# A change to a kernel

A Trainium2 kernel in raw Bass. Each change is traced through the code before it is run; then its result is given, and at the end why.

## The kernel

This version passes the check below. Parts that the changes do not touch are left out, as marked.

~~~python
import math
from contextlib import ExitStack
import concourse.bass as bass
from concourse import mybir
F32 = mybir.dt.float32
BF16 = mybir.dt.bfloat16
I32 = mybir.dt.int32
F32R = mybir.dt.float32r
ALU = mybir.AluOpType
ACT = mybir.ActivationFunctionType
AX = mybir.AxisListType
ds = bass.ds
P = 128
B, T, D = 2, 1024, 512
TOK = B * T
KD = D // P
CH = 512
NCH = TOK // CH
NT = TOK // P
HD = 16
VD = 2 * HD
NH = D // VD
# ... lines 23 to 29 left out
FROWS = SROWS + 2
HALF = P // 2
STACK_LOADS = 2 * (len(Q_PART) + len(K_PART))
KT = T // P
QC = T // CH
QPC = CH // P
HEADS = B * NH
SBUF_ALIGN = 32
GT = 2
GROUPS = FT // GT
# ... lines 40 to 45 stand in the diff
MASKED = -1e30
ZERO_POINT = 128.0
PRING = 4
RING = 4
# ... lines 50 to 53 left out
PART_BUFFERS = 3
# ... lines 55 to 58 left out
        self.name, self.k_dims, self.v_dims, self.causal = name, k_dims, v_dims, causal
# ... lines 60 to 62 left out
        tiles = list(range(self.q_tiles + self.k_tiles))
# ... lines 64 to 76 left out
        later = [x[1] for x in self.items[self.items.index(("shift", 0)):] if x[0] == "unit"]
# ... lines 78 to 118 left out
        for _ in range(HEADS):
# ... lines 120 to 147 left out
L0 = Layer("l0", D, D, False, "VUQWWPRSUWRQVQVVWRQRUUQWUUURRQWQURSQWWXURUVRQWUVRQVQWWRVRQSWWQVSPTTRVSWWWVQR",
           24, (4, 3))
L1 = Layer("l1", D // 4, D // 4, True, "PVRWSQVTQRVUVRWWWUUQRVQWRURWXQRUQUVWRUQVWUVURQRQWTQVRVUWWWQUV",
           20, (3, 2))
class Area:
    def __init__(self, ctx, nc, name, size):
        self.nc, self.name = nc, name
        self.offset = -(-nc.sbuf_base // SBUF_ALIGN) * SBUF_ALIGN
        self.whole = ctx.enter_context(nc.sbuf_tensor(name, [P, size], F32))
    def taken_by(self, user, shape, dtype, at=0):
        return self.nc.alloc_sbuf_tensor_at(f"{self.name}_{user}", shape, dtype, offset=self.offset + 4 * at)
class Split:
    def __init__(self, hi, lo):
        self.hi, self.lo = hi, lo
    def __getitem__(self, at):
        return Split(self.hi[at], self.lo[at])
def product(pe, out, terms, start=True, stop=True):
    passes = [x for lhs, rhs in terms for x in ((lhs.hi, rhs.hi), (lhs.hi, rhs.lo), (lhs.lo, rhs.hi))]
    for i, (lhs, rhs) in enumerate(passes):
        last = pe.matmul(out, lhs, rhs, start=start and i == 0, stop=stop and i == len(passes) - 1)
    return last
# ... lines 169 to 176 stand in the diff
    first_load = xT_d is not None
    attn = attn_area.whole
    with ExitStack() as ctx:
        sb = lambda n, s, d: ctx.enter_context(nc.sbuf_tensor(f"{L.name}_{n}", s, d))
        ps = lambda n, s, d: ctx.enter_context(nc.psum_tensor(f"{L.name}_{n}", s, d))
        sem = lambda n: ctx.enter_context(nc.semaphore(f"{L.name}_{n}"))
# ... lines 183 to 189 stand in the diff
        part = [[sb(f"part{r}{i}", [P, CH], F32R) for i in range(PARTS)] for r in range(PART_BUFFERS)]
        q = [early_q] + [xT.hi[:, 2 * (i % 2):2 * (i % 2) + 2, (i // 2) * T:(i // 2 + 1) * T] for i in range(PAIR_RING)]
# ... lines 192 to 214 left out
        stored = [sem(f"stored{r}") for r in range(PART_BUFFERS)]
# ... lines 216 to 218 left out
        scored, exped, masked, summed, out_copied = (sem("scored"), sem("exped"), sem("masked"), sem("summed"),
                                                     sem("out_copied"))
# ... lines 221 to 227 stand in the diff
            jobs += [(x_stage[:, i, 0:CH], xT[:, i, 0:CH], None) for i in range(KD)]
        qk_jobs = len(jobs)
# ... lines 230 to 319 left out
        def _(pool):
# ... lines 321 to 326 left out
            if first_load:
                for c in range(1, NCH):
                    pool.wait_ge(x_in[c], 16)
                    for i in range(KD):
                        at = (slice(None), i, slice(c * CH, (c + 1) * CH))
# ... lines 332 to 337 stand in the diff
                        off = L.steps[s][2]
                        part = prob[(n * S + s) % PRING][:, :, off:off + P]
# ... lines 340 to 350 stand in the diff
                if L.bank_at[item] >= RING:
                    pe.wait_ge(freed, L.bank_at[item] - RING + 1)
# ... lines 353 to 570 left out
def tile_pipeline(engine, *stages, written_out=WRITTEN_OUT):
    def step(i, par, live=lambda t: True):
        for lag, f in stages:
            if live(i - lag):
                f(i - lag, (par - lag) % 2)
    for i in range(written_out):
        step(i, i % 2, lambda t: t >= 0)
    if written_out < NT:
        with engine.Fori(0, (NT - written_out) // 2, 1) as j:
            for par in range(2):
# ... lines 581 to 642 stand in the diff
                dve.tensor_tensor(normed_T[par].lo[:, :, :], p_nT[:, par, :, :], normed_T[par].hi[:, :, :],
                                  ALU.subtract).then_inc(turned_lo, 1)
            def rest_of_y(t, par):
# ... lines 646 to 725 stand in the diff
        converted = pool.tensor_scalar(piece, piece.bitcast(I32), 1.0, -ZERO_POINT, ALU.mult, ALU.add)
        if done is not None:
            converted.then_inc(done, 1)
def ffn_group_loads(stage, weights, g):
    gate, up, down = weights
# ... lines 731 to 744 stand in the diff
                                               for a in (w[i].hi, w[i].lo)))
        wg, wu, wd = ([cut(i, part, k=k) for i in range(2)] for part, k in ((0, KD), (1, KD), (2, GT)))
# ... lines 747 to 750 left out
        stats = sb("stats", [P, QPC, 6], F32)
        mv = sb("mv", [P, QPC, 2], F32)
        std, rstd, offset = sb("std", [P, QPC], F32), sb("rstd", [P, QPC], F32), sb("offset", [P, QPC], F32)
        group_scales = [sb(f"group_scales{i}", [P, 2, GT], F32) for i in range(2)]
# ... lines 755 to 757 left out
        p_yT = p_d[:, 2:4, :].rearrange("p b (k n) -> p b k n", k=KD)
        loaded, w_in, w_real, w_scaled = sem("loaded"), sem("w_in"), sem("w_real"), sem("w_scaled")
        w_hi, w_lo, scales_ready = sem("w_hi"), sem("w_lo"), sem("scales_ready")
        g_done, u_done, silu_done = sem("g_done"), sem("u_done"), sem("silu_done")
        h_done, h_hi, h_lo = sem("h_done"), sem("h_hi"), sem("h_lo")
        d_done, added, stat1, stat2 = sem("d_done"), sem("added"), sem("stat1"), sem("stat2")
        std_done, rstd_done, offset_done, y_done = sem("std_done"), sem("rstd_done"), sem("offset_done"), sem("y_done")
        y_turned, y_hi, y_lo = sem("y_turned"), sem("y_hi"), sem("y_lo")
        block = ctx.enter_context(nc.Block())
# ... lines 767 to 774 left out
        def _(sp):
            def load(g, par):
                wait_from_first(sp, d_done, (g - 1) * (NCH * QPC))
                for dst, src in ffn_group_loads(stage[par], weights, g):
                    sp.dma_start(dst, src).then_inc(w_in, 16)
            for dst, src in loads:
                sp.dma_start(dst, src).then_inc(loaded, 16)
            load(1, 1)
            with sp.Fori(0, GROUPS // 2 - 1, 1) as j:
                for par in range(2):
                    load(2 * j + 2 + par, par)
            sp.wait_ge(loaded, 16 * len(loads))
            sp.wait_ge(w_in, 16 * 3 * (GROUPS - 1))
        @block.gpsimd
        def _(pool):
            for g in range(1, GROUPS):
                pool.wait_ge(w_in, 16 * 3 * g)
                convert_weights(pool, areas[g % 2], w_real)
        @block.tensor
        def _(pe):
# ... lines 795 to 804 left out
            def down(n, c, par, banks, turned=None):
                pe.wait_ge(h_lo, GT * n + GT)
                for t in range(QPC):
                    if turned is not None:
                        turn(turned * QPC + t)
                    wait_from_first(pe, added, n * QPC + t + 1 - banks)
# ... lines 811 to 813 left out
            def turn(u):
                pe.wait_ge(y_done, u + 1)
                wait_from_first(pe, y_lo, u - 1)
                for i in range(KD):
# ... lines 818 to 824 stand in the diff
                    if not (isinstance(g, int) and n == 0):
                        banks = 2 if isinstance(g, int) and g and c else QPC
                        turned = c - 2 if isinstance(g, int) and g and c >= 2 else None
# ... lines 828 to 833 left out
        def _(act):
            def gate_up(g, c, par):
                n = g * NCH + c
                for i in range(GT):
                    m = n * GT + i
                    act.wait_ge(g_done, m + 1)
                    if c == 0 and i == 0:
                        act.wait_ge(scales_ready, g + 1)
# ... lines 842 to 844 left out
                    act.wait_ge(h_done, m + 1)
# ... lines 846 to 855 stand in the diff
                act.wait_ge(stat2, (c + 1) * QPC)
                wait_from_first(act, rstd_done, c)
                act.activation(std[:, :], mv[:, :, 1], ACT.Sqrt, bias=C.eps[:, 0:1]).then_inc(std_done, 1)
                act.wait_ge(offset_done, c + 1)
                for t in range(QPC):
                    tile = x[:, c * QPC + t, :]
                    act.activation(tile, tile, ACT.Identity, bias=offset[:, t:t + 1], scale=rstd[:, t:t + 1]
                                   ).then_inc(y_done, 1)
            def y_value(c):
                for t in range(QPC):
                    u = c * QPC + t
                    act.wait_ge(y_turned, u + 1)
                    act.activation(xT.hi[:, :, u * P:(u + 1) * P], p_yT[:, t % 2, :, :], ACT.Copy).then_inc(y_hi, 1)
            def group(g, par):
                for c in range(NCH):
# ... lines 871 to 876 left out
                    else:
# ... lines 878 to 885 stand in the diff
            y_value(NCH - 1)
        @block.vector
        def _(dve):
# ... lines 889 to 917 left out
            def add(n, c, final=False, turned=None):
# ... lines 919 to 931 left out
                if final:
# ... lines 933 to 936 left out
                    dve.scalar_tensor_tensor(out=offset[:, :], in0=mv[:, :, 0], scalar=-1.0, in1=rstd[:, :],
                                             op0=ALU.mult, op1=ALU.mult).then_inc(offset_done, 1)
            def prepare(g, par, i):
                if i == 0:
                    wait_from_first(dve, silu_done, (g - 1) * (NCH * GT))
                    wait_from_first(dve, h_done, (g - 1) * (NCH * GT))
                    dve.tensor_copy(group_scales[par][:, :, :], scales[:, :, ds(g * GT, GT)]).then_inc(scales_ready, 1)
                if i == 2:
                    wait_from_first(dve, w_real, 3 * g)
                    for k in range(GT):
                        cols = slice(2 * GW + k * D, 2 * GW + (k + 1) * D)
# ... lines 948 to 954 stand in the diff
                last = isinstance(g, int) and g > 0
                for c in range(NCH):
                    n = g * NCH + c
                    gate_up(g, c, par)
                    if not (isinstance(g, int) and n == 0):
                        add(n - 1, (c - 1) % NCH, last and c > 0, c - 2 if last and c >= 2 else None)
# ... lines 961 to 1051 stand in the diff
    with ExitStack() as ctx:
        sb = lambda n, s, d: ctx.enter_context(nc.sbuf_tensor(f"set_{n}", s, d))
        sem = lambda n: ctx.enter_context(nc.semaphore(f"set_{n}"))
# ... lines 1055 to 1060 left out
        block = ctx.enter_context(nc.Block())
        @block.sync
        def _(sp):
            for dst, src in loads:
                sp.dma_start(dst, src).then_inc(rest_in, 16)
            for l in range(2):
                for e in range(2):
                    for f in range(2):
                        sp.dma_start(vec[:, l, e, f, :], lambdas[l][2 * e + f].partition_broadcast(P)
                                     ).then_inc(v_in, 16)
                for i in range(P // VD):
                    sp.dma_start(norm_w[i * VD:(i + 1) * VD, l:l + 1], norm_ws[l].unsqueeze(1)).then_inc(rest_in, 16)
            sp.wait_ge(rest_in, 16 * (len(loads) + 2 * (P // VD)))
        @block.gpsimd
        def _(pool):
            pool.memset(C.ident[:, :], 0.0).then_inc(blank, 1)
            pool.memset(C.eps[:, :], EPS).then_inc(blank, 1)
            pool.wait_ge(blank, 2)
            pool.affine_select(out=C.ident[:, :], in_=C.ident[:, :], compare_op=ALU.not_equal, fill=1.0, base=0,
                               pattern=[[-1, P]], channel_multiplier=1)
        @block.vector
        def _(dve):
            dve.wait_ge(v_in, 16 * 8)
            dve.tensor_tensor(prod[:, :, :, :], vec[:, :, :, 0, :], vec[:, :, :, 1, :], ALU.mult).then_inc(products, 1)
            dve.wait_ge(products, 1)
            dve.tensor_reduce(dots[:, :, :], prod[:, :, :, :], AX.X, ALU.add).then_inc(products, 1)
            dve.wait_ge(exps, 1)
            for l in range(2):
                dve.scalar_tensor_tensor(out=neg_lambda[l][:, :], in0=lam[:, l, 1:2], scalar=-LAMBDA_INIT,
                                         in1=lam[:, l, 0:1], op0=ALU.add, op1=ALU.subtract)
        @block.scalar
        def _(act):
            act.wait_ge(products, 2)
            act.activation(lam[:, :, :], dots[:, :, :], ACT.Exp).then_inc(exps, 1)
def program(nc, A, out):
    dram = lambda n, s, d: nc.dram_tensor(n, s, d, kind="Internal").ap()
    q_parts = [dram(f"q_parts{l}", (B * D // HD, PARTS * HD, T), F32) for l in range(2)]
    k_parts = [dram(f"k_parts{l}", (B * L.k_dims // HD, PARTS * HD, T), F32) for l, L in enumerate((L0, L1))]
    x0 = A["L0_attn_x"].rearrange("b t d -> (b t) d")
    out = out.rearrange("b t d -> (b t) d")
    with ExitStack() as ctx:
        sb = lambda n, s, d: ctx.enter_context(nc.sbuf_tensor(n, s, d))
        C = Constants()
        C.ident = sb("ident", [P, P], F32)
        C.eps = sb("eps", [P, 1], F32)
# ... lines 1106 to 1111 stand in the diff
        xT_rooms = [Area(ctx, nc, f"xT{i}", KD * TOK) for i in range(2)]
        xT = Split(*(room.taken_by("all", [P, KD, TOK], F32R) for room in xT_rooms))
        attn_area = Area(ctx, nc, "attn", NT * D)
        attn = attn_area.whole
        wo_area = Area(ctx, nc, "wo", KD * D)
        wo_stage = wo_area.whole[:, :].rearrange("p (k n) -> p k n", k=KD)
        by_k = lambda a: a.rearrange("(k p) n -> p k n", p=P)
        qkv0_w = [A[f"L0_attn_{w}_T"] for w in ("wq", "wk", "wv")]
        x_stage = x[:, :].rearrange("p (k n) -> p k n", k=KD)
        setup_phase(
            nc, C, [[A[f"L{l}_attn_lambda_{x}"] for x in ("q1", "k1", "q2", "k2")] for l in range(2)], neg_lambda,
            [A["L0_attn_subln_w"], A["L1_attn_ln_w"]], norm_w,
            [(attn[:, 0:KD * D].rearrange("p (k n) -> p k n", k=KD), by_k(qkv0_w[0])),
# ... lines 1125 to 1165 stand in the diff
         "L0_attn_subln_w", "L0_ffn_down_scale", "L1_attn_lambda_q1",
         "L1_attn_lambda_k1", "L1_attn_lambda_q2", "L1_attn_lambda_k2", "L1_attn_ln_w", "L1_ffn_scale_weight",
# ... lines 1168 to 1180 left out
    A = {name: nc.dram_tensor(f"in_{name}", a.shape, mybir.dt.from_np(a.dtype), kind="ExternalInput").ap()
         for name, a in arrays.items()}
# ... lines 1183 to 1186 left out
~~~

## The check

Each version is built for the chip and then run in the instruction-level simulator with its race detector on. The run must end, and the outputs must be finite and agree with the reference within bounds. A version can fail by a data race, a semaphore race, a deadlock, NaN or inf, wrong values, a read of memory that it has not written, or a refusal by the build. The simulator fills memory that was never written with NaN and refuses most reads of bytes that still belong to an earlier tile.

## Change 1, to the kernel above

~~~diff
--- before.py
+++ after.py
@@ -40,6 +40,9 @@
 GROUP_BUFFERS = 2
 H_SIZE = GROUP_BUFFERS * GT * CH
 WRITTEN_OUT = 6
+LAST_LAG = 6
+HALVINGS = VD.bit_length()
+MIX_WRITTEN_OUT = 8
 GW = KD * GT * P
 EPS = 1e-5
 LAMBDA_INIT = 0.8 - 0.6 * math.exp(-0.3 * 12)
@@ -169,8 +172,8 @@
 def wait_from_first(engine, semaphore, count):
     if not isinstance(count, int) or count > 0:
         engine.wait_ge(semaphore, count)
-def attention_phase(nc, L, xT, q_parts_d, k_parts_d, v_sb, attn_area, w_first, neg_lambda, C, early_q, early_k, loads, w_d=None,
-                    x_stage=None, xT_d=None):
+def attention_phase(nc, L, xT, q_parts_d, k_parts_d, v_sb, attn_area, w_first, neg_lambda, C, early_q, early_k, mean_sq, wo, norm_w,
+                    loads, w_d=None, x_stage=None, xT_d=None):
     S, U, KH, MT = len(L.steps), len(L.pairs), L.k_heads, L.q_tiles + L.k_tiles
     PAIRS = HEADS // 2
     widths = [D, L.k_dims, L.v_dims]
@@ -183,7 +186,7 @@
         w_at = [KD * sum(widths[:i]) for i in range(3)]
         staged = [attn_area.whole[:, w_first + at:w_first + at + KD * x].rearrange("p (k n) -> p k n", k=KD)
                   for at, x in zip(w_at, widths)]
-        w_area = Area(ctx, nc, f"{L.name}_w_hi", max(KD * sum(widths), PRING * 2 * CH + 2 * CH + 2 * QPC * VD))
+        w_area = Area(ctx, nc, f"{L.name}_w_hi", max(KD * sum(widths), PRING * 2 * CH + 2 * CH + 2 * QPC * VD + KT * VD))
         w = [Split(w_area.taken_by(f"w{n}", [P, KD, x], F32R, at),
                    attn_area.taken_by(f"{L.name}_w{n}_lo", [P, KD, x], F32R, w_first + at))
              for n, at, x in zip("qkv", w_at, widths)]
@@ -221,7 +224,9 @@
         filled, freed = sem("filled"), sem("freed")
         shift_made, shift_copied = sem("shift_made"), sem("shift_copied")
         out_recip, out_kept = sem("out_recip"), sem("out_kept")
-        loaded = sem("loaded")
+        loaded, squared, wo_ready = sem("loaded"), sem("squared"), sem("wo_ready")
+        squares = w_area.taken_by("squares", [P, KT, VD], F32, PRING * 2 * CH + 2 * CH + 2 * QPC * VD)
+        wo_stage, wo_split = wo
         block = ctx.enter_context(nc.Block())
         jobs = [(staged[0][:, i, :], w[0][:, i, :], None) for i in range(KD)]
         if first_load:
@@ -332,6 +337,34 @@
                         pool.tensor_copy(xT.hi[at], x_stage[at]).then_inc(pool_hi, 1)
                         pool.wait_ge(pool_hi, (c - 1) * KD + i + 1)
                         pool.tensor_tensor(xT.lo[at], x_stage[at], xT.hi[at], ALU.subtract).then_inc(pool_lo, 1)
+            def square(n):
+                tiles = attn[:, :].rearrange("p (t c) -> p t c", c=D)
+                rows = slice((n // NH) * KT, (n // NH + 1) * KT)
+                head = tiles[:, rows, (n % NH) * VD:(n % NH + 1) * VD]
+                pool.wait_ge(out_kept, QC * (n + 1))
+                if n:
+                    pool.wait_ge(squared, HALVINGS * n)
+                pool.tensor_tensor(squares[:, :, :], head, head, ALU.mult).then_inc(squared, 1)
+                for i in range(1, HALVINGS):
+                    width = VD >> i
+                    to = squares[:, :, 0:width] if width > 1 else mean_sq[:, rows, n % NH:n % NH + 1]
+                    pool.wait_ge(squared, HALVINGS * n + i)
+                    pool.tensor_tensor(to, squares[:, :, 0:width], squares[:, :, width:2 * width], ALU.add
+                                       ).then_inc(squared, 1)
+            def prepare_wo(step):
+                k, what = divmod(step, 3)
+                if step == 0:
+                    pool.wait_ge(loaded, 16 * len(loads))
+                elif step > 0:
+                    pool.wait_ge(wo_ready, step)
+                if what == 0:
+                    op = pool.tensor_scalar(wo_stage[:, k, :], wo_stage[:, k, :], norm_w, 1.0 - LAMBDA_INIT, ALU.mult,
+                                            ALU.mult)
+                elif what == 1:
+                    op = pool.tensor_copy(wo_split.hi[:, k, :], wo_stage[:, k, :])
+                else:
+                    op = pool.tensor_tensor(wo_split.lo[:, k, :], wo_stage[:, k, :], wo_split.hi[:, k, :], ALU.subtract)
+                op.then_inc(wo_ready, 1)
             for n in range(HEADS):
                 for s in range(S):
                     if diagonal(s):
@@ -340,11 +373,15 @@
                         pool.wait_ge(exped, 2 * (n * S + s + 1))
                         pool.affine_select(out=part, in_=part, compare_op=ALU.is_ge, fill=0.0, base=0,
                                            pattern=[[0, 2], [1, P]], channel_multiplier=-1).then_inc(masked, 1)
+                if n:
+                    square(n - 1)
+                if HEADS // 2 < n <= HEADS // 2 + 3 * KD:
+                    prepare_wo(n - HEADS // 2 - 1)
                 if n == 1:
                     pool.wait_ge(summed, 2 * S)
                     for dst, src in loads:
                         pool.dma_start(dst, src).then_inc(loaded, 16)
-            pool.wait_ge(loaded, 16 * len(loads))
+            square(HEADS - 1)
         @block.tensor
         def _(pe):
             def take_bank(item):
@@ -581,62 +618,121 @@
                 step(2 * j + (written_out + par), par)
     for i in range(NT, NT + max(lag for lag, _ in stages)):
         step(i, i % 2, lambda t: t < NT)
-def mix_phase(nc, name, attn, wo_area, norm_w, x, xT, C, loads, convert=None):
+class FirstGroup:
+    def __init__(self, area, w, d_scale):
+        self.area, self.w, self.d_scale = area, w, d_scale
+class LastProduct:
+    def __init__(self, stage, w, scale, bias, out_d):
+        self.stage, self.w, self.scale, self.bias, self.out_d = stage, w, scale, bias, out_d
+def mix_phase(nc, name, attn, mean_sq, wo, x, xT, C, loads, first=None, last=None):
     with ExitStack() as ctx:
         sb = lambda n, s, d: ctx.enter_context(nc.sbuf_tensor(f"{name}_{n}", s, d))
         ps = lambda n, s, d: ctx.enter_context(nc.psum_tensor(f"{name}_{n}", s, d))
         sem = lambda n: ctx.enter_context(nc.semaphore(f"{name}_{n}"))
-        wo_stage = wo_area.whole[:, :].rearrange("p (k n) -> p k n", k=KD)
-        wo = Split(sb("wo_hi", [P, KD, D], F32R), wo_area.taken_by(f"{name}_wo_lo", [P, KD, D], F32R))
-        square = sb("square", [P, D], F32)
-        mean_sq = sb("mean_sq", [P, NH], F32)
-        rms = sb("rms", [P, NH], F32)
-        inv_rms = sb("inv_rms", [P, NH], F32)
+        inv_rms = sb("inv_rms", [P, NT, NH], F32)
         normed = [sb(f"normed{i}", [P, D], F32) for i in range(2)]
         normed_T = [Split(sb(f"normed_T{i}_hi", [P, KD, P], F32R), sb(f"normed_T{i}_lo", [P, KD, P], F32R))
                     for i in range(2)]
-        stats = sb("stats", [P, 6], F32)
-        mv = sb("mv", [P, 2], F32)
+        norms = 2 if last else 1
+        stats = [sb(f"stats{i}", [P, 6], F32) for i in range(norms)]
+        mv = [sb(f"mv{i}", [P, 2], F32) for i in range(norms)]
         idle = sb("idle", [P, 1], F32)
-        std, rstd, offset = sb("std", [P, 1], F32), sb("rstd", [P, 1], F32), sb("offset", [P, 1], F32)
+        std, rstd, offset = ([sb(f"{n}{i}", [P, 1], F32) for i in range(norms)] for n in ("std", "rstd", "offset"))
         p_nT = ps("p_nT", [P, 2, KD, P], F32)
         p_o = ps("p_o", [P, 2, D], F32)
         p_yT = ps("p_yT", [P, 2, KD, P], F32)
-        wo_scaled, wo_hi, wo_lo, loaded = sem("wo_scaled"), sem("wo_hi"), sem("wo_lo"), sem("loaded")
-        squared, summed, rooted, inverted, scaled = (sem("squared"), sem("summed"), sem("rooted"), sem("inverted"),
-                                                     sem("scaled"))
+        p_last = ps("p_last", [P, 2, D], F32)
+        loaded, rooted, inverted, scaled, prepared = (sem("loaded"), sem("rooted"), sem("inverted"), sem("scaled"),
+                                                      sem("prepared"))
         turned, turned_hi, turned_lo, projected = sem("turned"), sem("turned_hi"), sem("turned_lo"), sem("projected")
         added, stat1, stat2, std_done, rstd_done, offset_done, y_done = (
-            sem("added"), sem("stat1"), sem("stat2"), sem("std_done"), sem("rstd_done"), sem("offset_done"),
-            sem("y_done"))
+            [sem(f"{n}{i}") for i in range(norms)]
+            for n in ("added", "stat1", "stat2", "std_done", "rstd_done", "offset_done", "y_done"))
         y_turned, y_hi, y_lo = sem("y_turned"), sem("y_hi"), sem("y_lo")
+        if last:
+            last_done, biased, stored = sem("last_done"), sem("biased"), sem("stored")
         block = ctx.enter_context(nc.Block())
         tile = lambda t: x[:, ds(t, 1), :].squeeze(1)
+        @block.sync
+        def _(sp):
+            for dst, src in loads:
+                sp.dma_start(dst, src).then_inc(loaded, 16)
+            if last:
+                for t in range(NT):
+                    sp.wait_ge(y_done[1], t + 1)
+                    sp.dma_start(last.out_d[t * P:(t + 1) * P, :], x[:, t, :]).then_inc(stored, 16)
+                sp.wait_ge(stored, 16 * NT)
+            sp.wait_ge(loaded, 16 * len(loads))
         @block.gpsimd
         def _(pool):
-            for dst, src in loads:
-                pool.dma_start(dst, src).then_inc(loaded, 16)
-            pool.wait_ge(loaded, 16 * len(loads))
-            if convert is not None:
-                convert_weights(pool, convert)
+            def normalise_heads(t):
+                if t == 0:
+                    pool.wait_ge(inverted, 1)
+                if t >= 2:
+                    pool.wait_ge(turned, t - 1)
+                pool.tensor_tensor(normed[t % 2][:, :].rearrange("p (h w) -> p h w", w=VD),
+                                   attn[:, t * D:(t + 1) * D].rearrange("p (h w) -> p h w", w=VD),
+                                   inv_rms[:, t, :].unsqueeze(2).to_broadcast([P, NH, VD]), ALU.mult
+                                   ).then_inc(scaled, 1)
+            def prepare_first(i):
+                real, hi, lo = first.area.whole, first.w.hi, first.w.lo
+                if i == 0:
+                    pool.wait_ge(loaded, 16 * len(loads))
+                if i:
+                    pool.wait_ge(prepared, i)
+                if i < 3:
+                    piece = slice(i * GW, (i + 1) * GW)
+                    op = pool.tensor_scalar(real[:, piece], real[:, piece].bitcast(I32), 1.0, -ZERO_POINT, ALU.mult,
+                                            ALU.add)
+                elif i < 3 + GT:
+                    piece = slice(2 * GW + (i - 3) * D, 2 * GW + (i - 2) * D)
+                    op = pool.tensor_tensor(real[:, piece], real[:, piece], first.d_scale, ALU.mult)
+                elif i < 6 + GT:
+                    piece = slice((i - 3 - GT) * GW, (i - 2 - GT) * GW)
+                    op = pool.tensor_copy(hi[:, piece], real[:, piece])
+                else:
+                    piece = slice((i - 6 - GT) * CH, (i - 5 - GT) * CH)
+                    op = pool.tensor_tensor(lo[:, piece], real[:, piece], hi[:, piece], ALU.subtract)
+                op.then_inc(prepared, 1)
+            def prepare_last(i):
+                what, k = divmod(i, KD)
+                if i == 0:
+                    pool.wait_ge(loaded, 16 * len(loads))
+                if i:
+                    pool.wait_ge(prepared, i)
+                if what == 0:
+                    op = pool.tensor_tensor(last.stage[:, k, :], last.stage[:, k, :], last.scale, ALU.mult)
+                elif what == 1:
+                    op = pool.tensor_copy(last.w.hi[:, k, :], last.stage[:, k, :])
+                else:
+                    op = pool.tensor_tensor(last.w.lo[:, k, :], last.stage[:, k, :], last.w.hi[:, k, :], ALU.subtract)
+                op.then_inc(prepared, 1)
+            def add_bias(t):
+                pool.wait_ge(y_turned, t + 1)
+                pool.tensor_tensor(x[:, t, :], x[:, t, :], last.bias, ALU.add).then_inc(biased, 1)
+            pieces = (6 + GT + 3 * GW // CH) if first else 0
+            for t in range(NT + LAST_LAG):
+                if t < NT:
+                    normalise_heads(t)
+                if first and 2 <= t < NT:
+                    for i in range((t - 2) * pieces // (NT - 2), (t - 1) * pieces // (NT - 2)):
+                        prepare_first(i)
+                if last and 1 <= t <= LAST_LAG - 1:
+                    for i in range((t - 1) * 3 * KD // (LAST_LAG - 1), t * 3 * KD // (LAST_LAG - 1)):
+                        prepare_last(i)
+                if last and 0 <= t - LAST_LAG + 1 < NT:
+                    add_bias(t - LAST_LAG + 1)
         @block.vector
         def _(dve):
-            def invert(t, par):
-                dve.wait_ge(rooted, t + 1)
-                wait_from_first(dve, scaled, t)
-                dve.reciprocal(inv_rms[:, :], rms[:, :]).then_inc(inverted, 1)
-                dve.wait_ge(inverted, t + 1)
-                wait_from_first(dve, turned, t - 1)
-                dve.tensor_tensor(normed[par][:, :].rearrange("p (h w) -> p h w", w=VD),
-                                  attn[:, ds(t * D, D)].rearrange("p (h w) -> p h w", w=VD),
-                                  inv_rms[:, :].unsqueeze(2).to_broadcast([P, NH, VD]), ALU.mult).then_inc(scaled, 1)
-            def scalars(t, par):
-                dve.wait_ge(std_done, t + 1)
-                wait_from_first(dve, y_done, t)
-                dve.reciprocal(rstd[:, :], std[:, :]).then_inc(rstd_done, 1)
-                dve.wait_ge(rstd_done, t + 1)
-                dve.scalar_tensor_tensor(out=offset[:, :], in0=mv[:, 0:1], scalar=-1.0, in1=rstd[:, :],
-                                         op0=ALU.mult, op1=ALU.mult).then_inc(offset_done, 1)
+            def scalars(l):
+                def of(t, par):
+                    dve.wait_ge(std_done[l], t + 1)
+                    wait_from_first(dve, y_done[l], t)
+                    dve.reciprocal(rstd[l][:, :], std[l][:, :]).then_inc(rstd_done[l], 1)
+                    dve.wait_ge(rstd_done[l], t + 1)
+                    dve.scalar_tensor_tensor(out=offset[l][:, :], in0=mv[l][:, 0:1], scalar=-1.0, in1=rstd[l][:, :],
+                                             op0=ALU.mult, op1=ALU.mult).then_inc(offset_done[l], 1)
+                return of
             def rest_of_turned(t, par):
                 dve.wait_ge(turned_hi, t + 1)
                 wait_from_first(dve, projected, t - 1)
@@ -646,80 +742,82 @@
                 dve.wait_ge(y_hi, t + 1)
                 dve.tensor_tensor(xT.lo[:, :, ds(t * P, P)], p_yT[:, par, :, :], xT.hi[:, :, ds(t * P, P)],
                                   ALU.subtract).then_inc(y_lo, 1)
-            def mean_squares(t, par):
-                dve.wait_ge(squared, t + 1)
-                wait_from_first(dve, rooted, t)
-                dve.tensor_reduce(mean_sq[:, :], square[:, :].rearrange("p (h w) -> p h w", w=VD), AX.X,
-                                  ALU.add).then_inc(summed, 1)
-            def add(t, par):
-                dve.wait_ge(projected, t + 1)
-                dve.tensor_tensor(tile(t), p_o[:, par, :], tile(t), ALU.add).then_inc(added, 1)
-                dve.wait_ge(added, t + 1)
-                dve.memset(idle[:, :], 0.0)
-                dve.bn_stats(stats[:, :], tile(t)).then_inc(stat1, 1)
-                dve.wait_ge(stat1, t + 1)
-                wait_from_first(dve, offset_done, t)
-                dve.memset(idle[:, :], 0.0)
-                dve.bn_aggr(mv[:, :], stats[:, :]).then_inc(stat2, 1)
-            for k in range(KD):
-                dve.tensor_scalar(wo_stage[:, k, :], wo_stage[:, k, :], norm_w, 1.0 - LAMBDA_INIT, ALU.mult,
-                                  ALU.mult).then_inc(wo_scaled, 1)
-            for k in range(KD):
-                dve.wait_ge(wo_hi, k + 1)
-                dve.tensor_tensor(wo.lo[:, k, :], wo_stage[:, k, :], wo.hi[:, k, :], ALU.subtract).then_inc(wo_lo, 1)
-            tile_pipeline(dve, (1, invert), (4, scalars), (2, rest_of_turned), (6, rest_of_y), (0, mean_squares),
-                          (3, add))
+            def add(l):
+                def of(t, par):
+                    if l:
+                        dve.wait_ge(last_done, t + 1)
+                        dve.wait_ge(biased, t + 1)
+                    else:
+                        dve.wait_ge(projected, t + 1)
+                    p_sum = p_last if l else p_o
+                    dve.tensor_tensor(tile(t), p_sum[:, par, :], tile(t), ALU.add).then_inc(added[l], 1)
+                    dve.wait_ge(added[l], t + 1)
+                    dve.memset(idle[:, :], 0.0)
+                    dve.bn_stats(stats[l][:, :], tile(t)).then_inc(stat1[l], 1)
+                    dve.wait_ge(stat1[l], t + 1)
+                    wait_from_first(dve, offset_done[l], t)
+                    dve.memset(idle[:, :], 0.0)
+                    dve.bn_aggr(mv[l][:, :], stats[l][:, :]).then_inc(stat2[l], 1)
+                return of
+            dve.wait_ge(rooted, 1)
+            dve.reciprocal(inv_rms[:, :, :], inv_rms[:, :, :]).then_inc(inverted, 1)
+            later = ((LAST_LAG + 1, scalars(1)), (LAST_LAG, add(1))) if last else ()
+            tile_pipeline(dve, (3, scalars(0)), (1, rest_of_turned), (5, rest_of_y), (2, add(0)), *later,
+                          written_out=MIX_WRITTEN_OUT)
         @block.scalar
         def _(act):
-            def root(t, par):
-                act.wait_ge(summed, t + 1)
-                wait_from_first(act, inverted, t)
-                act.activation(rms[:, :], mean_sq[:, :], ACT.Sqrt, bias=C.eps[:, 0:1], scale=1.0 / VD
-                               ).then_inc(rooted, 1)
-            def deviation(t, par):
-                act.wait_ge(stat2, t + 1)
-                wait_from_first(act, rstd_done, t)
-                act.activation(std[:, :], mv[:, 1:2], ACT.Sqrt, bias=C.eps[:, 0:1]).then_inc(std_done, 1)
+            def deviation(l):
+                def of(t, par):
+                    act.wait_ge(stat2[l], t + 1)
+                    wait_from_first(act, rstd_done[l], t)
+                    act.activation(std[l][:, :], mv[l][:, 1:2], ACT.Sqrt, bias=C.eps[:, 0:1]).then_inc(std_done[l], 1)
+                return of
             def turned_value(t, par):
                 act.wait_ge(turned, t + 1)
                 wait_from_first(act, projected, t - 1)
                 act.activation(normed_T[par].hi[:, :, :], p_nT[:, par, :, :], ACT.Copy).then_inc(turned_hi, 1)
-            def squares(t, par):
-                wait_from_first(act, summed, t)
-                act.activation(square[:, :], attn[:, ds(t * D, D)], ACT.Square).then_inc(squared, 1)
-            def normalise(t, par):
-                act.wait_ge(offset_done, t + 1)
-                act.activation(tile(t), tile(t), ACT.Identity, bias=offset[:, 0:1], scale=rstd[:, 0:1]
-                               ).then_inc(y_done, 1)
+            def normalise(l):
+                def of(t, par):
+                    act.wait_ge(offset_done[l], t + 1)
+                    act.activation(tile(t), tile(t), ACT.Identity, bias=offset[l][:, 0:1], scale=rstd[l][:, 0:1]
+                                   ).then_inc(y_done[l], 1)
+                return of
             def y_value(t, par):
                 act.wait_ge(y_turned, t + 1)
                 act.activation(xT.hi[:, :, ds(t * P, P)], p_yT[:, par, :, :], ACT.Copy).then_inc(y_hi, 1)
-            for k in range(KD):
-                act.wait_ge(wo_scaled, k + 1)
-                act.activation(wo.hi[:, k, :], wo_stage[:, k, :], ACT.Copy).then_inc(wo_hi, 1)
-            tile_pipeline(act, (1, root), (4, deviation), (2, turned_value), (6, y_value), (0, squares),
-                          (4, normalise))
+            act.activation(inv_rms[:, :, :], mean_sq[:, :, :], ACT.Sqrt, bias=C.eps[:, 0:1], scale=1.0 / VD
+                           ).then_inc(rooted, 1)
+            later = ((LAST_LAG + 1, deviation(1)), (LAST_LAG + 1, normalise(1))) if last else ()
+            tile_pipeline(act, (3, deviation(0)), (1, turned_value), (5, y_value), (3, normalise(0)), *later,
+                          written_out=MIX_WRITTEN_OUT)
         @block.tensor
         def _(pe):
             def turn(t, par):
                 pe.wait_ge(scaled, t + 1)
                 wait_from_first(pe, turned_lo, t - 1)
                 for i in range(KD):
-                    last = pe.transpose(p_nT[:, par, i, :], normed[par][:, i * P:(i + 1) * P], C.ident[:, :])
-                last.then_inc(turned, 1)
+                    turning = pe.transpose(p_nT[:, par, i, :], normed[par][:, i * P:(i + 1) * P], C.ident[:, :])
+                turning.then_inc(turned, 1)
             def project(t, par):
                 pe.wait_ge(turned_lo, t + 1)
-                wait_from_first(pe, added, t - 1)
+                wait_from_first(pe, added[0], t - 1)
                 product(pe, p_o[:, par, :], [(normed_T[par][:, i, :], wo[:, i, :]) for i in range(KD)]
                         ).then_inc(projected, 1)
             def turn_y(t, par):
-                pe.wait_ge(y_done, t + 1)
+                pe.wait_ge(y_done[0], t + 1)
                 wait_from_first(pe, y_lo, t - 1)
                 for i in range(KD):
-                    last = pe.transpose(p_yT[:, par, i, :], x[:, t, i * P:(i + 1) * P], C.ident[:, :])
-                last.then_inc(y_turned, 1)
-            pe.wait_ge(wo_lo, KD)
-            tile_pipeline(pe, (3, project), (5, turn_y), (1, turn), written_out=NT)
+                    turning = pe.transpose(p_yT[:, par, i, :], x[:, t, i * P:(i + 1) * P], C.ident[:, :])
+                turning.then_inc(y_turned, 1)
+            def project_last(t, par):
+                if t == 0:
+                    pe.wait_ge(prepared, 3 * KD)
+                pe.wait_ge(y_lo, t + 1)
+                wait_from_first(pe, added[1], t - 1)
+                product(pe, p_last[:, par, :], [(xT[:, i, t * P:(t + 1) * P], last.w[:, i, :]) for i in range(KD)]
+                        ).then_inc(last_done, 1)
+            later = ((LAST_LAG, project_last),) if last else ()
+            tile_pipeline(pe, (2, project), (4, turn_y), (0, turn), *later, written_out=NT)
 def convert_weights(pool, area, done=None):
     for i in range(3):
         piece = area.whole[:, i * GW:(i + 1) * GW]
@@ -731,14 +829,13 @@
     cut = lambda i, **sizes: stage[:, i * GW:(i + 1) * GW].rearrange("p (k n) -> p k n", **sizes)
     return [(cut(0, k=KD), gate[:, :, ds(g * (GT * P), GT * P)]), (cut(1, k=KD), up[:, :, ds(g * (GT * P), GT * P)]),
             (cut(2, k=GT), down[:, ds(g * GT, GT), :])]
-def ffn_phase(nc, weights, areas, d_scale, room, scales, x, xT, C, loads):
+def ffn_phase(nc, weights, areas, first_w, d_scale, room, scales, x, xT, C, loads):
     name = "ffn"
     with ExitStack() as ctx:
         sb = lambda n, s, d: ctx.enter_context(nc.sbuf_tensor(f"{name}_{n}", s, d))
         ps = lambda n, s, d: ctx.enter_context(nc.psum_tensor(f"{name}_{n}", s, d))
         sem = lambda n: ctx.enter_context(nc.semaphore(f"{name}_{n}"))
-        w = [Split(sb(f"w{i}_hi", [P, 3 * GW], F32R), area.taken_by("lo", [P, 3 * GW], F32R))
-             for i, area in enumerate(areas)]
+        w = [first_w, Split(sb("w1_hi", [P, 3 * GW], F32R), areas[1].taken_by("lo", [P, 3 * GW], F32R))]
         stage = [area.whole[:, :].bitcast(I32) for area in areas]
         real = [area.whole[:, :] for area in areas]
         cut = lambda i, part, **sizes: Split(*(a[:, part * GW:(part + 1) * GW].rearrange("p (k n) -> p k n", **sizes)
@@ -818,7 +915,7 @@
                     last = pe.transpose(p_yT[:, u % 2, i, :], x[:, u, i * P:(i + 1) * P], C.ident[:, :])
                 last.then_inc(y_turned, 1)
             def group(g, par):
-                pe.wait_ge(w_lo, 3 * g + 3)
+                wait_from_first(pe, w_lo, 3 * g)
                 for c in range(NCH):
                     n = g * NCH + c
                     gate_up(n, c, par)
@@ -846,10 +943,9 @@
                     wait_from_first(act, d_done, (n - 1) * QPC)
                     act.activation(h.hi[:, c % 2, i, :], h_full[i % 2][:, :], ACT.Copy).then_inc(h_hi, 1)
             def prepare(g, par, i):
-                if not isinstance(g, int) or g:
-                    act.wait_ge(w_real, 3 * g + i - 2)
+                act.wait_ge(w_real, 3 * g + i - 2)
                 if i == 2:
-                    act.wait_ge(w_scaled, GT * g + GT)
+                    act.wait_ge(w_scaled, GT * g)
                 piece = slice(i * GW, (i + 1) * GW)
                 act.activation(w[par].hi[:, piece], real[par][:, piece], ACT.Copy).then_inc(w_hi, 1)
             def deviation(c):
@@ -878,8 +974,6 @@
                         for i in PREPARED[c]:
                             wait_from_first(act, d_done, g * NCH * QPC)
                             prepare(g + 1, 1 - par, i)
-            for i in range(3):
-                prepare(0, 0, i)
             over_groups(act, group)
             y_value(NCH - 2)
             deviation(NCH - 1)
@@ -948,7 +1042,7 @@
                         dve.tensor_tensor(real[par][:, cols], real[par][:, cols], d_scale[:, :], ALU.mult
                                           ).then_inc(w_scaled, 1)
                 piece = slice(i * GW, (i + 1) * GW)
-                dve.wait_ge(w_hi, 3 * g + i + 1)
+                dve.wait_ge(w_hi, 3 * g + i - 2)
                 dve.tensor_tensor(w[par].lo[:, piece], real[par][:, piece], w[par].hi[:, piece], ALU.subtract
                                   ).then_inc(w_lo, 1)
             def group(g, par):
@@ -961,91 +1055,11 @@
                     if not last:
                         for i in PREPARED[c]:
                             prepare(g + 1, 1 - par, i)
-            for i in range(3):
-                prepare(0, 0, i)
+            dve.tensor_copy(group_scales[0][:, :, :], scales[:, :, 0:GT]).then_inc(scales_ready, 1)
             over_groups(dve, group)
             add(GROUPS * NCH - 1, NCH - 1, True, NCH - 2)
             for t in range(QPC):
                 rest_of_y((NCH - 1) * QPC + t)
-def linear_phase(nc, w_area, scale, bias, x, xT, out_d, C):
-    name = "lin"
-    BANKS = 4
-    with ExitStack() as ctx:
-        sb = lambda n, s, d: ctx.enter_context(nc.sbuf_tensor(f"{name}_{n}", s, d))
-        ps = lambda n, s, d: ctx.enter_context(nc.psum_tensor(f"{name}_{n}", s, d))
-        sem = lambda n: ctx.enter_context(nc.semaphore(f"{name}_{n}"))
-        w_stage = w_area.whole[:, :].rearrange("p (k n) -> p k n", k=KD)
-        w = Split(sb("w_hi", [P, KD, D], F32R), w_area.taken_by("lin_w_lo", [P, KD, D], F32R))
-        stats = sb("stats", [P, 6], F32)
-        mv = sb("mv", [P, 2], F32)
-        idle = sb("idle", [P, 1], F32)
-        std, rstd, offset = sb("std", [P, 1], F32), sb("rstd", [P, 1], F32), sb("offset", [P, 1], F32)
-        p_o = ps("p_o", [P, 2, D], F32)
-        w_scaled, w_hi, w_lo = sem("w_scaled"), sem("w_hi"), sem("w_lo")
-        o_done, biased, added, stat1, stat2, std_done, rstd_done, offset_done, y_done = (
-            sem("o_done"), sem("biased"), sem("added"), sem("stat1"), sem("stat2"), sem("std_done"),
-            sem("rstd_done"), sem("offset_done"), sem("y_done"))
-        stored = sem("stored")
-        block = ctx.enter_context(nc.Block())
-        tile = lambda t: x[:, ds(t, 1), :].squeeze(1)
-        @block.sync
-        def _(sp):
-            for t in range(NT):
-                sp.wait_ge(y_done, t + 1)
-                sp.dma_start(out_d[t * P:(t + 1) * P, :], x[:, t, :]).then_inc(stored, 16)
-            sp.wait_ge(stored, 16 * NT)
-        @block.gpsimd
-        def _(pool):
-            with pool.Fori(0, NT, 1) as t:
-                pool.tensor_tensor(tile(t), tile(t), bias, ALU.add).then_inc(biased, 1)
-        @block.tensor
-        def _(pe):
-            def project(t, par):
-                wait_from_first(pe, added, t - 1)
-                product(pe, p_o[:, par, :], [(xT[:, i, t * P:(t + 1) * P], w[:, i, :]) for i in range(KD)]
-                        ).then_inc(o_done, 1)
-            pe.wait_ge(w_lo, KD)
-            tile_pipeline(pe, (0, project), written_out=NT)
-        @block.scalar
-        def _(act):
-            def deviation(t, par):
-                act.wait_ge(stat2, t + 1)
-                wait_from_first(act, rstd_done, t)
-                act.activation(std[:, :], mv[:, 1:2], ACT.Sqrt, bias=C.eps[:, 0:1]).then_inc(std_done, 1)
-            def normalise(t, par):
-                act.wait_ge(offset_done, t + 1)
-                act.activation(tile(t), tile(t), ACT.Identity, bias=offset[:, 0:1], scale=rstd[:, 0:1]
-                               ).then_inc(y_done, 1)
-            for k in range(KD):
-                act.wait_ge(w_scaled, k + 1)
-                act.activation(w.hi[:, k, :], w_stage[:, k, :], ACT.Copy).then_inc(w_hi, 1)
-            tile_pipeline(act, (1, deviation), (1, normalise))
-        @block.vector
-        def _(dve):
-            def add(t, par):
-                dve.wait_ge(o_done, t + 1)
-                dve.wait_ge(biased, t + 1)
-                dve.tensor_tensor(tile(t), p_o[:, par, :], tile(t), ALU.add).then_inc(added, 1)
-                dve.wait_ge(added, t + 1)
-                dve.memset(idle[:, :], 0.0)
-                dve.bn_stats(stats[:, :], tile(t)).then_inc(stat1, 1)
-                dve.wait_ge(stat1, t + 1)
-                wait_from_first(dve, offset_done, t)
-                dve.memset(idle[:, :], 0.0)
-                dve.bn_aggr(mv[:, :], stats[:, :]).then_inc(stat2, 1)
-            def scalars(t, par):
-                dve.wait_ge(std_done, t + 1)
-                wait_from_first(dve, y_done, t)
-                dve.reciprocal(rstd[:, :], std[:, :]).then_inc(rstd_done, 1)
-                dve.wait_ge(rstd_done, t + 1)
-                dve.scalar_tensor_tensor(out=offset[:, :], in0=mv[:, 0:1], scalar=-1.0, in1=rstd[:, :],
-                                         op0=ALU.mult, op1=ALU.mult).then_inc(offset_done, 1)
-            for k in range(KD):
-                dve.tensor_tensor(w_stage[:, k, :], w_stage[:, k, :], scale, ALU.mult).then_inc(w_scaled, 1)
-            for k in range(KD):
-                dve.wait_ge(w_hi, k + 1)
-                dve.tensor_tensor(w.lo[:, k, :], w_stage[:, k, :], w.hi[:, k, :], ALU.subtract).then_inc(w_lo, 1)
-            tile_pipeline(dve, (1, scalars), (0, add))
 class Constants:
     pass
 def setup_phase(nc, C, lambdas, neg_lambda, norm_ws, norm_w, loads):
@@ -1106,6 +1120,7 @@
         neg_lambda = [sb(f"neg_lambda{l}", [P, 1], F32) for l in range(2)]
         norm_w = sb("norm_w", [P, 2], F32)
         scales = sb("scales", [P, 2, FT], F32)
+        mean_sq = sb("mean_sq", [P, NT, NH], F32)
         x_area = Area(ctx, nc, "x", NT * D)
         x = x_area.whole
         x_tiles = x[:, :].rearrange("p (t c) -> p t c", c=D)
@@ -1125,41 +1140,54 @@
              (x_stage[:, :, 0:CH], by_k(A["x_T"])[:, :, 0:CH]),
              (scales[:, 0, :], A["L0_ffn_gate_scale_T"]), (scales[:, 1, :], A["L0_ffn_up_scale_T"])])
         with ExitStack() as layer:
-            v_sb = layer.enter_context(nc.sbuf_tensor("v_all0", [P, NT * L0.v_dims], F32))
-            attention_phase(nc, L0, xT, q_parts[0], k_parts[0], v_sb, attn_area, 0, neg_lambda[0][:, 0:1], C,
+            v_area = Area(layer, nc, "v_all0", NT * L0.v_dims)
+            wo = (wo_stage, Split(v_area.taken_by("wo_hi", [P, KD, D], F32R), wo_area.taken_by("wo_lo0", [P, KD, D], F32R)))
+            attention_phase(nc, L0, xT, q_parts[0], k_parts[0], v_area.whole, attn_area, 0, neg_lambda[0][:, 0:1], C,
                             x_area.taken_by("early_q", [P, 2, TOK], F32R)[:, :, 0:T],
-                            x_area.taken_by("early_k", [P, 2, TOK], F32R, 2 * TOK)[:, :, 0:T],
+                            x_area.taken_by("early_k", [P, 2, TOK], F32R, 2 * TOK)[:, :, 0:T], mean_sq, wo,
+                            norm_w[:, 0:1],
                             [(x_tiles, x0.rearrange("(t p) d -> p t d", p=P)), (wo_stage, by_k(A["L0_attn_wo_T"]))],
                             qkv0_w, x_stage, A["x_T"])
         with ExitStack() as layer:
+            wo_room = Area(layer, nc, "wo_room", KD * D)
+            assert wo_room.offset == v_area.offset
             ffn_areas = [Area(layer, nc, f"ffn_w{i}", 3 * GW) for i in range(2)]
+            first_w = Split(layer.enter_context(nc.sbuf_tensor("first_hi", [P, 3 * GW], F32R)),
+                            ffn_areas[0].taken_by("lo", [P, 3 * GW], F32R))
             d_scale = layer.enter_context(nc.sbuf_tensor("d_scale", [P, D], F32))
             w_gud = [by_k(A[f"L0_ffn_{w}_w_T"]) for w in ("gate", "up", "down")]
             loads = [(d_scale[:, :], A["L0_ffn_down_scale"].partition_broadcast(P))]
-            mix_phase(nc, "mix0", attn, wo_area, norm_w[:, 0:1], x_tiles, xT, C,
-                      loads + ffn_group_loads(ffn_areas[0].whole[:, :].bitcast(I32), w_gud, 0), ffn_areas[0])
+            mix_phase(nc, "mix0", attn, mean_sq, wo[1], x_tiles, xT, C,
+                      loads + ffn_group_loads(ffn_areas[0].whole[:, :].bitcast(I32), w_gud, 0),
+                      FirstGroup(ffn_areas[0], first_w, d_scale[:, :]))
             qkv1_loads, w_at = [], 2 * H_SIZE
             for w in ("Wq", "Wk", "Wv"):
                 src = by_k(A[f"L1_attn_{w}_T"])
                 width = KD * src.shape[2]
                 qkv1_loads.append((attn[:, w_at:w_at + width].rearrange("p (k n) -> p k n", k=KD), src))
                 w_at += width
-            ffn_phase(nc, w_gud, ffn_areas, d_scale, attn_area, scales, x_tiles, xT, C, qkv1_loads)
+            ffn_phase(nc, w_gud, ffn_areas, first_w, d_scale, attn_area, scales, x_tiles, xT, C, qkv1_loads)
         with ExitStack() as layer:
+            wo1_hi = layer.enter_context(nc.sbuf_tensor("wo1_hi", [P, KD, D], F32R))
             v_sb = layer.enter_context(nc.sbuf_tensor("v_all1", [P, NT * L1.v_dims], F32))
             early = ExitStack()
             early_q = early.enter_context(nc.sbuf_tensor("early_q", [P, 2, T], F32R))
             early_k = early.enter_context(nc.sbuf_tensor("early_k", [P, 1, T], F32R))
+            wo = (wo_stage, Split(wo1_hi, wo_area.taken_by("wo_lo1", [P, KD, D], F32R)))
             attention_phase(nc, L1, xT, q_parts[1], k_parts[1], v_sb, attn_area, 2 * H_SIZE, neg_lambda[1][:, 0:1], C,
-                            early_q[:, :, :], early_k[:, :, :], [(wo_stage, by_k(A["L1_attn_Wo_T"]))])
+                            early_q[:, :, :], early_k[:, :, :], mean_sq, wo, norm_w[:, 1:2],
+                            [(wo_stage, by_k(A["L1_attn_Wo_T"]))])
             early.close()
             lin_area = Area(layer, nc, "lin_w", KD * D)
+            lin_stage = lin_area.whole[:, :].rearrange("p (k n) -> p k n", k=KD)
+            lin_w = Split(layer.enter_context(nc.sbuf_tensor("lin_w_hi", [P, KD, D], F32R)),
+                          lin_area.taken_by("lin_w_lo", [P, KD, D], F32R))
             lin_rows = layer.enter_context(nc.sbuf_tensor("lin_rows", [P, 2, D], F32))
-            mix_phase(nc, "mix1", attn, wo_area, norm_w[:, 1:2], x_tiles, xT, C,
-                      [(lin_area.whole[:, :].rearrange("p (k n) -> p k n", k=KD), by_k(A["L1_ffn_weight_T"])),
+            mix_phase(nc, "mix1", attn, mean_sq, wo[1], x_tiles, xT, C,
+                      [(lin_stage, by_k(A["L1_ffn_weight_T"])),
                        (lin_rows[:, 0, :], A["L1_ffn_scale_weight"].partition_broadcast(P)),
-                       (lin_rows[:, 1, :], A["L1_ffn_bias"].partition_broadcast(P))])
-            linear_phase(nc, lin_area, lin_rows[:, 0, :], lin_rows[:, 1, :], x_tiles, xT, out, C)
+                       (lin_rows[:, 1, :], A["L1_ffn_bias"].partition_broadcast(P))],
+                      last=LastProduct(lin_stage, lin_w, lin_rows[:, 0, :], lin_rows[:, 1, :], out))
 TRANSPOSED = ["L0_attn_wq", "L0_attn_wk", "L0_attn_wv", "L0_attn_wo", "L0_ffn_gate_w", "L0_ffn_up_w",
               "L0_ffn_down_w", "L1_attn_Wq", "L1_attn_Wk", "L1_attn_Wv", "L1_attn_Wo", "L1_ffn_weight"]
 PLAIN = ["L0_attn_x", "L0_attn_lambda_q1", "L0_attn_lambda_k1", "L0_attn_lambda_q2", "L0_attn_lambda_k2",
~~~

### Trace

1. The hunks in order.
 - Constants: LAST_LAG=6, HALVINGS=6 (VD=32), MIX_WRITTEN_OUT=8.
 - `attention_phase`: takes `mean_sq, wo, norm_w`; `w_area` gains KT*VD=256 floats; new `squared`, `wo_ready`, `squares`; Pool gains `square` and `prepare_wo`.
 - `mix_phase`: head scaling moves to Pool, loads to sync, wo preparation is gone, `FirstGroup`/`LastProduct` work is added, per-norm semaphores become lists, `p_last` is new, lags shrink.
 - `ffn_phase`: group 0 arrives ready, so counts shift by one group.
 - `linear_phase`: removed.
 - `program`: `mean_sq`, `v_area`, `wo_room`, `first_w`, `wo1_hi`, `lin_w`.

2. `square(n)`: one multiply, then i=1..5 with widths 16, 8, 4, 2, 1. That is 6 increments per head, matching HALVINGS. n=0: the multiply makes 1, the add i=1 waits 1, and so on to 6. n=1 starts at `wait_ge(squared, 6)`, so the final read of `squares` precedes the overwrite. The last head waits 186 and ends at 192. The width-1 add writes `mean_sq[:, rows, n%16]` as [P,8,1], equal to its inputs. 32 heads fill all 16x16 columns.

3. Does `out_kept` at `QC * (n + 1)` mean that the head is in `attn`? QC=2, so the count fits one increment per chunk. The instruction that increments it is left out; if it marked an intermediate buffer, the square would race with the attn write. No printed line shows that.

4. `squares` sits at float 5376 of `w_area`, ending at 5632. L0's area is max(6144, 5632)=6144, with the V weights at 4096..6143. Square(0) follows a finished head output. The existing buffers up to 5376 already cover part of the V weights, which every V product reads, so those products are over. L1's weights end at 3072.

5. Can Pool deadlock in `square(n - 1)`? It is placed after all masks of head n, so PE can progress through head n. Only if outputs of n-1 were emitted after masked work of n+1 would it stick; that schedule is left out and nothing printed suggests it.

6. `prepare_wo`: n=17..28 gives steps 0..11, each waiting for the previous count; step 0 waits `loaded`, whose DMAs were issued at n=1. `wo_hi` occupies the first 2048 floats of `v_area`. Is batch 0's V still read? The first hi write is at n=18, after square(17) waited for 36, which lies past heads 0..15. With tile-major V those floats are tiles 0..3 of batch 0, dead by then. `lo` is an in-place subtract on `wo_stage` bytes, after the hi copy.

7. Are `wo_hi` bytes intact for mix0? `wo_room` reserves KD*D floats at the same offset, and an assert enforces it. Allocation issues no instruction here, and the ffn areas come after. L1 uses `wo1_hi`, outside the early buffers.

8. Mix, PE against the rest, at step i. `project(i-2)` needs `turned_lo` i-1, from DVE step i-1. `turn_y(i-4)` needs `y_done[0]` i-3, from ACT step i-1. `turn(i)` needs Pool's `scaled` i+1. `project_last(i-6)` needs `y_lo` i-5, from DVE's lag-5 stage at step i-1. ACT `deviation(0)` of i-3 needs `stat2` from `add` at DVE step i-1. DVE `scalars(0)` of i-3 needs ACT's deviation at step i, which precedes `normalise` there. No cycle appears.

9. Second norm: `add(1)` of i-6 needs `last_done` from PE step i and `biased` i-5 from Pool step i-1. `add_bias(u)` runs at Pool step u+5 and waits `y_turned` u+1 from PE step u+4. Pool has by then issued `normalise_heads` up to u+5, so PE is not starved. Pool ends at t=21; u=15 falls at t=20.

10. `prepare_last`: t=1..5 covers 0..2, 2..4, 4..7, 7..9, 9..12, so 12 items. PE waits `prepared` 12=3*KD at step 6. `prepare_first`: pieces=6+2+6=14 over t=2..15, one each. i=0..2 convert, 3..4 multiply the down rows by `d_scale`, 5..7 copy hi, 8..13 write lo in six chunks of 512, covering 3072=3*GW. Each waits for `prepared` i.

11. Loop form: written_out 8 exceeds the largest lag 7, so the Fori (4 trips of two) never touches negative tiles. Middle trip j=1, par=0: i=10, lag 7 gives t=3, parity 1, as required. The tail runs i=16..22 for DVE and ACT.

12. x tile ownership: ACT normalise, PE transpose, Pool bias after `y_turned`, DVE add after `biased`, ACT normalise(1) after `offset_done[1]`, DMA after `y_done[1]`. Each handover has a wait. `normed[t%2]` is rewritten only after `turned` t-1, that is, tile t-2 transposed.

13. PSUM: four tensors of 4 KiB make 16 KiB, exactly 8 banks. `p_last[par]` is reused after `added[1]` t-1, so tile t-2 has been read. In `p_yT` and `p_nT` ACT reads first, DVE waits its semaphore, and PE waits the lo count. The PSUM page of the Trainium skill has two engines on one bank and quadrant collide; these waits separate them.

14. Engine legality: Pool touches only SBUF in all new operations. Moving loads to sync would refuse a cast; the Trainium skill's DMA page ties casts to GpSimd. ffn weights use an I32 bitcast, already loaded by sync. `L1_ffn_weight`'s host dtype is left out; it is scaled without a zero point, which fits F32.

15. FFN counts: g=1, i=0 has ACT wait `w_real` 1, DVE `w_hi` 1, PE `w_lo` 3; i=2 waits `w_scaled` 2. Pool converts from g=1 only, so these match. Group 0 skips its waits and uses `first_w`, finished in the mix block. `scales_ready` is 1 from the copy and ACT waits g+1=1. `load(2, 0)` waits `d_done` 16, so group 0's lo in `areas[0]` is no longer read.

16. Space: FFN gains 8 KiB of `wo_room` plus 1 KiB of `mean_sq`; L0 attention gains 1 KiB; L1 gains 10 KiB but has the smaller V. Full totals cannot be formed from printed lines.

17. Weighing: no printed count, cycle or overlap is wrong. Riskiest is Pool's read of `attn` in `square`, guarded by `pool.wait_ge(out_kept, QC * (n + 1))`, with the producer left out; next is `wo_hi` over live V, closed by square(17)'s wait. The forecast is a pass, with a data race at `square` the main alternative.

Verdict before the run: it passes the check (chance of passing: 70 in 100).

### Result

The version passed the check.

## Why change 1 passed

A near version read memory that it had not written, or went out of bounds:

~~~text
RuntimeError: Attempt to read data for sbuf tensor ffn_w0_lo_16337 (id: 89) accessed memory that's potentially conflicting with
  - ffn_w0_first_lo_15493 (line 161, 
~~~

From that version to this one:

~~~diff
--- before.py
+++ after.py
@@ -620,6 +620,6 @@
         step(i, i % 2, lambda t: t < NT)
 class FirstGroup:
-    def __init__(self, area, hi, d_scale):
-        self.area, self.hi, self.d_scale = area, hi, d_scale
+    def __init__(self, area, w, d_scale):
+        self.area, self.w, self.d_scale = area, w, d_scale
 class LastProduct:
     def __init__(self, stage, w, scale, bias, out_d):
@@ -676,5 +676,5 @@
                                    ).then_inc(scaled, 1)
             def prepare_first(i):
-                real, hi, lo = first.area.whole, first.hi, first.area.taken_by("first_lo", [P, 3 * GW], F32R)
+                real, hi, lo = first.area.whole, first.w.hi, first.w.lo
                 if i == 0:
                     pool.wait_ge(loaded, 16 * len(loads))
@@ -830,5 +830,5 @@
     return [(cut(0, k=KD), gate[:, :, ds(g * (GT * P), GT * P)]), (cut(1, k=KD), up[:, :, ds(g * (GT * P), GT * P)]),
             (cut(2, k=GT), down[:, ds(g * GT, GT), :])]
-def ffn_phase(nc, weights, areas, first_hi, d_scale, room, scales, x, xT, C, loads):
+def ffn_phase(nc, weights, areas, first_w, d_scale, room, scales, x, xT, C, loads):
     name = "ffn"
     with ExitStack() as ctx:
@@ -836,6 +836,5 @@
         ps = lambda n, s, d: ctx.enter_context(nc.psum_tensor(f"{name}_{n}", s, d))
         sem = lambda n: ctx.enter_context(nc.semaphore(f"{name}_{n}"))
-        w = [Split(hi, area.taken_by("lo", [P, 3 * GW], F32R))
-             for hi, area in zip((first_hi, sb("w1_hi", [P, 3 * GW], F32R)), areas)]
+        w = [first_w, Split(sb("w1_hi", [P, 3 * GW], F32R), areas[1].taken_by("lo", [P, 3 * GW], F32R))]
         stage = [area.whole[:, :].bitcast(I32) for area in areas]
         real = [area.whole[:, :] for area in areas]
@@ -1154,5 +1153,6 @@
             assert wo_room.offset == v_area.offset
             ffn_areas = [Area(layer, nc, f"ffn_w{i}", 3 * GW) for i in range(2)]
-            first_hi = layer.enter_context(nc.sbuf_tensor("first_hi", [P, 3 * GW], F32R))
+            first_w = Split(layer.enter_context(nc.sbuf_tensor("first_hi", [P, 3 * GW], F32R)),
+                            ffn_areas[0].taken_by("lo", [P, 3 * GW], F32R))
             d_scale = layer.enter_context(nc.sbuf_tensor("d_scale", [P, D], F32))
             w_gud = [by_k(A[f"L0_ffn_{w}_w_T"]) for w in ("gate", "up", "down")]
@@ -1160,5 +1160,5 @@
             mix_phase(nc, "mix0", attn, mean_sq, wo[1], x_tiles, xT, C,
                       loads + ffn_group_loads(ffn_areas[0].whole[:, :].bitcast(I32), w_gud, 0),
-                      FirstGroup(ffn_areas[0], first_hi, d_scale[:, :]))
+                      FirstGroup(ffn_areas[0], first_w, d_scale[:, :]))
             qkv1_loads, w_at = [], 2 * H_SIZE
             for w in ("Wq", "Wk", "Wv"):
@@ -1167,5 +1167,5 @@
                 qkv1_loads.append((attn[:, w_at:w_at + width].rearrange("p (k n) -> p k n", k=KD), src))
                 w_at += width
-            ffn_phase(nc, w_gud, ffn_areas, first_hi, d_scale, attn_area, scales, x_tiles, xT, C, qkv1_loads)
+            ffn_phase(nc, w_gud, ffn_areas, first_w, d_scale, attn_area, scales, x_tiles, xT, C, qkv1_loads)
         with ExitStack() as layer:
             wo1_hi = layer.enter_context(nc.sbuf_tensor("wo1_hi", [P, KD, D], F32R))
~~~

The change moves preparation of FFN group 0 into `mix_phase`, so its low part is written in one phase and read in another. The bytes are the same area that held the loaded weights. `prepare_first` writes them with `lo[:, piece]`, and `gate_up` and `down` in `ffn_phase` consume them as `w[0].lo`.

In the passing version both are one tensor. `first_w` is built once with `ffn_areas[0].taken_by("lo", [P, 3 * GW], F32R)`; `prepare_first` takes `first.w.lo`, and `ffn_phase` starts its list with `first_w`.

The near version passed only the high half across. It made the low half anew over the same offset: `taken_by("first_lo", ...)` at each of the 14 calls of `prepare_first`, and `taken_by("lo", ...)` inside `ffn_phase`. Its message names exactly these: a read of `ffn_w0_lo_16337` conflicts with `ffn_w0_first_lo_15493`. The rule comes from the message and the stated check: the simulator refuses most reads of bytes last written under one tensor through another tensor laid over them.

Order is not at issue. Group 0 is finished in the mix block before the FFN block. Both names have the same offset, shape and type, so the near version would likely read the right values on a chip (not run). `wo` is handed over in the same way, as one `Split` for `prepare_wo` and `mix_phase`.

The trace in hindsight. The forecast was right. Step 15 came nearest: "uses `first_w`, finished in the mix block" is true, but it never asks whether writer and reader share one tensor, and step 17 does not rank that place.

Step 1 is false for L0: "`w_area` gains KT*VD=256 floats". L0 stays at max(6144, 5632)=6144; only L1 grows, from 5376 to 5632. Step 11's "The tail runs i=16..22" holds for mix1 only; mix0's largest lag is 5, so its tail is 16..20.

Steps 3 and 5 rested on the left-out producer of `out_kept` and the left-out schedule, step 6 on an assumed tile-major V, step 14 on a guessed dtype, and step 16 formed no total. The pass settles these for the simulator and build, not for the chip.

To carry over. When preparation of an operand moves to an earlier phase and its bytes alias another buffer, check that the writer and the later reader hold the same tensor object, not two `taken_by` tensors at one offset.
